# A change to a kernel

A Trainium2 kernel in raw Bass. Each change is traced through the code before it is run; then its result is given, and at the end why.

## The inputs

From the reference program:

~~~python
kernel_name = 'mk_rec_standalone_d1_rec_r8_d56f49'
~~~

The reference program's inputs, by name, type and shape:

~~~text
r_feature_vals: float32 [1024, 39]
r_feature_ids: int32 [1024, 39]
L0_rec_emb: float32 [125000, 16]
L0_rec_bias_emb: float32 [125000, 1]
L0_rec_cin_W0: float32 [200, 1521]
L0_rec_cin_b0: float32 [200]
L0_rec_cin_W1: float32 [200, 3900]
L0_rec_cin_b1: float32 [200]
L0_rec_cin_W2: float32 [200, 3900]
L0_rec_cin_b2: float32 [200]
L0_rec_dnn_W0: float32 [400, 624]
L0_rec_dnn_b0: float32 [400]
L0_rec_dnn_W1: float32 [400, 400]
L0_rec_dnn_b1: float32 [400]
L0_rec_fc_W: float32 [1, 800]
L0_rec_fc_b: float32 [1]
~~~

## The kernel

This version passes the check below. Parts that the changes do not touch are left out, as marked.

~~~python
from contextlib import ExitStack
import concourse.bass as bass
from concourse import mybir
P = 128
BATCH = 1024
FIELDS = 39
DIM = 16
VOCAB = 125000
EMB_COLS = DIM + 1
OUTS = 200
HID = 100
DNN = 400
TILES = BATCH // P
CHUNKS = TILES * DIM
SHIFTS = FIELDS // 2 + 1
PAIRS = SHIFTS * FIELDS
K_LAYER = [PAIRS, HID * FIELDS, HID * FIELDS]
KT = [-(-(k + 1) // P) for k in K_LAYER]
COL0 = [2 * OUTS * sum(KT[:n]) for n in range(3)]
QUARTER = 32
H_QUARTER = HID // 4
Q_COLS = QUARTER * KT[1]
GROUP = 4
DENSE_K = [FIELDS * DIM, DNN]
ROWS = [[P] * k for k in KT] + [[min(P, k - t) for t in range(0, k, P)] for k in DENSE_K]
FIRST, SECOND = 3, 4
DKT = len(ROWS[FIRST]) + len(ROWS[SECOND])
# ... lines 28 to 33 left out
AX_X = mybir.AxisListType.X
H_MAIN = 96
M_MAIN = 31
M_ALL = 60
XT_COLS = 64
ONE = FIELDS
# ... lines 40 to 47 stand in the diff
PRING, DRING, BANKS = 3, 4, 3
def layer_of(kind, g):
    return g // 2 if kind == "P" else 1 + g // 6
def tiles_of(kind, g):
    if kind == "P":
        return range(GROUP * (g % 2), min(GROUP * (g % 2) + GROUP, KT[0] if g < 2 else KT[1]))
    return range(2 * GROUP + GROUP * (g % 6), min(3 * GROUP + GROUP * (g % 6), KT[1]))
def present(i):
    if not isinstance(i, int):
# ... lines 57 to 60 left out
def p_num(i, k):
    if not isinstance(i, int):
        return i * 6 + k
    first = {-1: 0, 0: 2, CHUNKS - 1: 6 * (CHUNKS - 1) - 2, CHUNKS: 6 * CHUNKS - 6}
    return first.get(i, 6 * i) + k
def d_num(i, d):
    if not isinstance(i, int):
        return i * 12 + (d - 6)
    return d if i == 0 else 12 * i - 6 + d if i < CHUNKS else 12 * CHUNKS - 12 + d
def p_slot(i, k):
    return p_num(i, k) % PRING if isinstance(i, int) else k % PRING
def d_slot(i, d):
    return d_num(i, d) % DRING if isinstance(i, int) else (d + 2) % DRING
def d_bank(i, d):
    return d_num(i, d) % BANKS if isinstance(i, int) else d % BANKS
def some(n):
    return not isinstance(n, int) or n > 0
def rec_kernel(nc, x_store, vals, ids, table, w0_ab, w0_ba, w1, w2, d0, d0_b, d1, d1_b, fc_w, fc_b, out):
    with ExitStack() as ctx:
        def sb(name, shape, dt):
            return ctx.enter_context(nc.sbuf_tensor(name, shape, dt))
        def sem(name):
            return ctx.enter_context(nc.semaphore(name))
        W = sb("W", [P, 2 * OUTS * sum(KT)], F32R)
        xrep = sb("xrep", [P, 2, KT[1], P], F32)
        l0x = sb("l0x", [P, L0_SLOTS, P], F32)
        prod_p = sb("prod_p", [P, PRING, GROUP * P], F32)
        xhi_p = sb("xhi_p", [P, PRING, GROUP * P], F32R)
        xlo_p = sb("xlo_p", [P, PRING, GROUP * P], F32R)
        xhi_d = sb("xhi_d", [P, DRING, GROUP * P], F32R)
        xlo_d = sb("xlo_d", [P, DRING, GROUP * P], F32R)
        raw = sb("raw", [P, FIELDS * EMB_COLS], F32)
        xin = sb("xin", [P, DIM, XT_COLS], F32)
        xt = sb("xt", [P, DIM, 2, QUARTER], F32)
        val = sb("val", [P, TILES * FIELDS], F32)
        idi = sb("idi", [P, TILES * FIELDS], I32)
        idx = sb("idx", [P, FIELDS], I32)
        fbias = sb("fbias", [P, TILES * FIELDS], F32)
        ident = sb("ident", [P, P], F32)
        fcw = sb("fcw", [P, 2 * OUTS + DNN], F32)
        fcb = sb("fcb", [P, 1], F32)
        hbuf = [sb("hbuf1", [P, P], F32), sb("hbuf2", [P, P], F32)]
        hrep_s = [sb("hrep_s1", [P, P], F32), sb("hrep_s2", [P, P], F32)]
        acc_lo = sb("acc_lo", [P, 3, OUTS], F32)
# ... lines 105 to 112 stand in the diff
        neg = prod_p[:, 1, 0:TILES * FIELDS]
        both = xrep[:].rearrange("p b t n -> p (b t n)")
        raw0 = [both[:, n * KT[0] * OUTS:(n + 1) * KT[0] * OUTS].rearrange("p (k o) -> p k o", o=OUTS)
                for n in range(2)]
        dense_w = W[:, COL0[1]:COL0[1] + DKT * 2 * DNN].rearrange("p (k two o) -> p k two o", two=2, o=DNN)
        NK = len(ROWS[FIRST])
        at = COL0[1] + DKT * 2 * DNN
        dx_hi = [W[:, at + s * NK * P:at + (s + 1) * NK * P] for s in range(3)]
        at += 3 * NK * P
        dx_lo = [W[:, at + s * NK * P:at + (s + 1) * NK * P] for s in range(3)]
        assert at + 3 * NK * P <= COL0[2]
# ... lines 124 to 126 left out
        dense_bias = l0x[:].rearrange("p s n -> p (s n)")[:, 0:2 * DNN]
        even, uneven = [xrep[:, n, :, :].rearrange("p t n -> p (t n)") for n in range(2)]
        dx = [xin[:].rearrange("p d x -> p (d x)")[:, 0:NK * P], xt[:].rearrange("p d j s -> p (d j s)")[:, 0:NK * P]]
        dx += [uneven[:, k * NK * P:(k + 1) * NK * P] for k in range(6)]
        D0_AT, D1_AT = BLOCK_M * P, BLOCK_M * P + NK * DNN
        assert 2 * DNN <= D0_AT and D1_AT <= 3 * BLOCK_M * P and D1_AT + 2 * DNN <= KT[1] * P
        D_PIECES = [(0, 3, D0_AT), (3, NK, D0_AT + 3 * DNN), (NK, NK + 2, 0), (NK + 2, DKT, 3 * BLOCK_M * P)]
        def dense_raw(a, b, at):
            return even[:, at:at + (b - a) * DNN].rearrange("p (k o) -> p k o", o=DNN)
        dense_h = [prod_p[:, s, :] for s in range(2)]
        dense_spent = acc_lo[:].rearrange("p n o -> p (n o)")[:, 0:DNN]
        acc = [ctx.enter_context(nc.psum_tensor(f"acc{n}", [P, 512], F32)) for n in range(3)]
        hrep = [ctx.enter_context(nc.psum_tensor(f"hrep{n + 1}", [P, 4, P], F32)) for n in range(2)]
        prod_d = [ctx.enter_context(nc.psum_tensor(f"prod_d{n}", [P, GROUP * P], F32)) for n in range(BANKS)]
        def dram(name, shape):
            return nc.dram_tensor(name, shape, F32, kind="Internal").ap()
        xs = dram("xs", (CHUNKS, M_ALL, P))
        lin_ab = dram("lin_ab", (KT[0] * P, OUTS))
        lin_ba = dram("lin_ba", (KT[0] * P, OUTS))
# ... lines 146 to 150 left out
        s_w = [sem(f"weights_loaded{n}") for n in range(3)]
        s_pad = sem("pads_set")
        s_wsum = sem("w0_summed")
# ... lines 154 to 160 left out
        s_pairs = sem("first_pairs_laid_out")
        s_pt = sem("first_pairs_turned")
        s_l0c = sem("first_layer0_inputs")
# ... lines 164 to 172 left out
        s_l0x = sem("layer0_inputs_loaded")
        s_xblk = [sem(f"input_block{n}_loaded") for n in range(4)]
        s_prod_p = sem("p_products")
# ... lines 176 to 190 left out
        s_dx = [sem(f"dense_x_loaded{n}") for n in range(TILES)]
# ... lines 192 to 208 left out
        def weights(layer):
            return W[:, COL0[layer]:COL0[layer] + KT[layer] * 2 * OUTS].rearrange(
                "p (k two o) -> p k two o", two=2, o=OUTS)
        def raw_weights(layer, a, b):
            if layer == 0:
                return raw0[0][:, a:b, :]
            if a >= ODD:
                return odd[layer][:, a - ODD:b - ODD, :]
            return weights(layer)[:, a:b, 1, :].bitcast(F32)
        ODD = KT[1] - 3
        BLOCK_SEM = [32, 32, 32, 64]
# ... lines 220 to 226 stand in the diff
            return (0, CHUNKS + 1) if isinstance(i, int) and i == CHUNKS else (layer - 1, i + 2 - layer)
        W2_AT = {4: 0, 5: 1, 6: 2, 7: 3, 8: 4}
        W_NEEDED = [{("P", 0): 1},
                    {("D", 0): 2, ("P", 2): 3, ("D", 2): 4, ("D", 4): 5, ("D", 5): 6},
# ... lines 231 to 237 stand in the diff
            for q in range(4):
                rows = lin[layer][used * q:used * (q + 1), :]
                engine.dma_start(rows[0:full * QUARTER, :].rearrange("(t s) o -> s t o", s=QUARTER),
                                 src[QUARTER * q:QUARTER * (q + 1), 0:full, :]).then_inc(s_lin[layer], 16)
                engine.dma_start(rows[full * QUARTER:used, :],
                                 src[QUARTER * q:QUARTER * q + used - full * QUARTER, full, :]).then_inc(
                                     s_lin[layer], 16)
        def load_weights(engine, layer, src):
            engine.wait_ge(s_lin[layer], 16 * LIN_DMAS[layer])
            to, rest = raw_weights(layer, 0, ODD), odd[layer]
            rows = lin[layer].rearrange("(h m) o -> h m o", m=FIELDS)
            s = s_w[layer]
            engine.dma_start(to[0:H_MAIN, :, :], rows[0:H_MAIN, 0:ODD, :]).then_inc(s, 16)
            engine.dma_start(rest[0:H_MAIN, 0:2, :], rows[0:H_MAIN, ODD:LAST_T, :]).then_inc(s, 16)
            for e in range(3):
                engine.dma_start(to[H_MAIN:P, BLOCK_M * e:BLOCK_M * (e + 1), :],
                                 rows[QUARTER * e:QUARTER * (e + 1), M_MAIN:FIELDS, :]).then_inc(s, 16)
            for i in range(4):
                engine.dma_start(to[H_MAIN + i:P:4, SPARE:ODD, :],
                                 rows[H_MAIN + i, 0:QUARTER, :].rearrange("(j t) o -> j t o", t=4)).then_inc(s, 16)
            engine.dma_start(rest[H_MAIN:P - 4, 0, :],
                             rows[H_MAIN:HID, QUARTER:FIELDS, :].rearrange("i j o -> j i o")).then_inc(s, 16)
            bias = H_QUARTER * FIELDS
            engine.dma_start(rest[P - 4:P - 3, 0, :],
                             src[bias % QUARTER:bias % QUARTER + 1, bias // QUARTER, :]).then_inc(s, 16)
            engine.dma_start(rest[H_MAIN:P, 1, :], rows[64:H_MAIN, LAST_T, :]).then_inc(s, 16)
            engine.dma_start(rest[:, 2, :],
                             rows[0:64, LAST_T, :].unsqueeze(0).broadcast_to([2, 64, OUTS])).then_inc(s, 16)
        @block.sync
        def _(sp):
# ... lines 268 to 276 left out
            def store_rows(first, at, count, done):
                for q in range(4):
                    for j, n in ((0, QUARTER), (1, M_ALL - QUARTER)):
                        sp.dma_start(
                            xs[bass.ds(first + at, count), QUARTER * j:QUARTER * j + n,
                               QUARTER * q:QUARTER * (q + 1)].rearrange("d c b -> c d b"),
                            xt[QUARTER * q:QUARTER * q + n, at:at + count, j, :]).then_inc(done, 16)
# ... lines 284 to 286 left out
                store_rows(tile * DIM, 0, DIM, s_xs)
            def store_dense_inputs(tile):
                sp.wait_ge(s_xs, tile * 128 + 128)
                waited()
                sp.dma_start(dense_in[bass.ds(tile, 1), :, :].rearrange("k (d m) n -> (k d) m n", m=FIELDS),
                             xs[bass.ds(tile * DIM, DIM), 0:FIELDS, :]).then_inc(s_din, 16)
# ... lines 293 to 307 stand in the diff
                sp.dma_start(xrep[0:H_MAIN, buf, t0:t0 + n, :].rearrange("p t n -> p (t n)"),
                             field_rows(c, t0, n).partition_broadcast(H_MAIN)).then_inc(s_xblk[e], 16)
                if e < 3:
                    sp.dma_start(xrep[H_MAIN:P, buf, t0:t0 + BLOCK_M, :].rearrange("p t n -> p (t n)"),
                                 field_rows(c, M_MAIN, BLOCK_M).partition_broadcast(QUARTER)).then_inc(
                                     s_xblk[e], 16)
                else:
                    x = field_rows(c, 0, M_ALL)
                    sp.dma_start(xrep[H_MAIN:P, buf, SPARE:SPARE + 4, :].rearrange("p t n -> p (t n)"),
                                 bass.AP(tensor=x.tensor, offset=x.offset,
                                         ap=[[4 * P, 8], [0, 4], [1, 4 * P]])).then_inc(s_xblk[e], 16)
                    x = field_rows(c, QUARTER, M_ALL - QUARTER)
                    sp.dma_start(xrep[H_MAIN:P - 4, buf, SPARE + 4, :],
                                 bass.AP(tensor=x.tensor, offset=x.offset,
                                         ap=[[P, 7], [0, 4], [1, P]])).then_inc(s_xblk[e], 16)
                    sp.dma_start(xrep[H_MAIN:P, buf, SPARE + 5, :],
                                 field_rows(c, LAST_T, 1).partition_broadcast(QUARTER)).then_inc(s_xblk[e], 16)
            def step(i, buf):
                if not isinstance(i, int) or i + 2 <= LAST:
                    sp.wait_ge(s_prod_p, p_num(i, 1) + 1)
# ... lines 328 to 338 left out
                if full:
                    sp.wait_ge(s_prod_p, p_num(i, 5) + 1)
# ... lines 341 to 344 left out
                    waited()
                load_block(i + 1, buf, 3)
            sp.wait_ge(s_xt0, 1)
            store_rows(0, 0, EARLY, s_x0)
            sp.wait_ge(s_x0, 128)
            sp.wait_ge(s_wlo, W_DONE[0])
# ... lines 351 to 357 stand in the diff
                sp.wait_ge(s_xblk[e], BLOCK_SEM[e])
                load_block(1, 1, e)
            load_weights(sp, 2, w2)
            sp.wait_ge(s_xt, 1)
            store_rows(0, EARLY, DIM - EARLY, s_xs)
            store_dense_inputs(0)
            step(1, 0)
            with sp.Fori(0, TILES - 1) as k:
                for j in range(DIM):
# ... lines 367 to 370 left out
                    step(k * DIM + (j + 2), (j + 1) % 2)
            for i in range(2 + DIM * (TILES - 1), LAST):
                step(i, (i + 1) % 2)
            sp.dma_start(dense_bias[:, 0:DNN], d0_b.partition_broadcast(P)).then_inc(s_dbias, 16)
            sp.dma_start(dense_bias[:, DNN:2 * DNN], d1_b.partition_broadcast(P)).then_inc(s_dbias, 16)
            whole, rest = DENSE_K[0] // P, DENSE_K[0] % P
            def load_dense(tile):
                to = dx[tile].rearrange("p (t n) -> p t n", n=P)
                sp.dma_start(to[:, 0:whole, :],
                             dense_in[tile, 0:whole * P, :].rearrange("(t p) n -> p t n", p=P)).then_inc(s_dx[tile], 16)
                sp.dma_start(to[0:rest, whole, :], dense_in[tile, whole * P:DENSE_K[0], :]).then_inc(s_dx[tile], 16)
            sp.wait_ge(s_din, 16 * TILES)
# ... lines 383 to 385 left out
            for a, b, at in D_PIECES[0:2]:
                sp.dma_start(dense_raw(a, b, at), d0[:, a:b, :]).then_inc(s_draw[0], 16)
            sp.wait_ge(s_prod_p, p_num(LAST, 5) + 1)
            sp.wait_ge(s_prod_d, d_num(LAST, 11) + 1)
            for a, b, at in D_PIECES[2:4]:
                sp.dma_start(dense_raw(a, b, at), d1[:, a - NK:b - NK, :]).then_inc(s_draw[1], 16)
            sp.wait_ge(s_prod_p, p_num(CHUNKS, 5) + 1)
# ... lines 393 to 399 left out
        def _(pool):
            def waited():
                pool.sem_inc(s_mark, 1)
            def copy_idx(tile, nth):
                nc.gpsimd.tensor_copy(idx[:], idi[:, bass.ds(tile * FIELDS, FIELDS)]).then_inc(s_idx, 1)
                pool.wait_ge(s_idx, nth)
                waited()
            def gather(m):
                nc.gpsimd.indirect_dma_start(
                    out=raw[:, m * EMB_COLS:(m + 1) * EMB_COLS], out_offset=None, in_=table,
                    in_offset=bass.IndirectOffsetOnAxis(ap=idx[:, m:m + 1], axis=0)).then_inc(s_gather, 16)
            def scale(tile, reuse):
# ... lines 412 to 416 left out
                rows = raw[:].rearrange("p (m d) -> p d m", d=EMB_COLS)
                v = val[:, bass.ds(tile * FIELDS, FIELDS)]
                more = M_ALL - FIELDS
                nc.gpsimd.tensor_tensor(xin[:, :, 0:FIELDS], rows[:, 0:DIM, :],
                                        v.unsqueeze(1).broadcast_to([P, DIM, FIELDS]), ALU.mult).then_inc(s_xin, 1)
                nc.gpsimd.tensor_tensor(xin[:, :, FIELDS:M_ALL], rows[:, 0:DIM, 0:more],
                                        v[:, 0:more].unsqueeze(1).broadcast_to([P, DIM, more]),
                                        ALU.mult).then_inc(s_xin, 1)
                nc.gpsimd.tensor_tensor(fbias[:, bass.ds(tile * FIELDS, FIELDS)], rows[:, DIM, :], v,
                                        ALU.mult).then_inc(s_xin, 1)
                pool.wait_ge(s_xin, 3 * tile + 3)
# ... lines 428 to 438 stand in the diff
                elif k == 4:
                    l, count = spread_of(i, 2)
                    pool.wait_ge(s_hrep[l], count * 2 - 1)
                if some(n - 2):
# ... lines 443 to 450 stand in the diff
                                        ALU.mult).then_inc(s_prod_p, 1)
# ... lines 452 to 457 stand in the diff
                return [g for kind, g in step_order(i) if kind == "P"]
            def step(i, par, ahead, rows=()):
                mine = p_groups(i)
                for at, k in enumerate(mine):
                    for m in rows[at * len(rows) // len(mine):(at + 1) * len(rows) // len(mine)]:
                        gather(m)
                    if at + 1 < len(mine):
                        product(i, par, mine[at + 1])
                    elif ahead is not None:
# ... lines 467 to 476 left out
            nc.gpsimd.memset(ident[:], 0.0).then_inc(s_ident, 1)
            pool.wait_ge(s_ident, 1)
            nc.gpsimd.affine_select(out=ident[:], in_=ident[:], compare_op=ALU.not_equal, fill=1.0, base=0,
# ... lines 480 to 519 left out
            nc.gpsimd.memset(prod_p[:, 0:2, DNN:GROUP * P], 0.0).then_inc(s_dpad, 1)
            def dense_weights_low(n):
                a, b, at = D_PIECES[n]
                pool.wait_ge(s_dwhi, n + 1)
                nc.gpsimd.tensor_tensor(dense_w[:, a:b, 1, :], dense_raw(a, b, at),
                                        dense_w[:, a:b, 0, :].bitcast(F32), ALU.subtract).then_inc(s_dwlo, 1)
            dense_weights_low(0)
            dense_weights_low(1)
            for tile in range(TILES):
# ... lines 529 to 533 left out
                nc.gpsimd.tensor_tensor(dx_lo[s], dx[tile], dx_hi[s].bitcast(F32), ALU.subtract).then_inc(s_dxlo, 1)
        @block.tensor
        def _(pe):
            def split_tile(bank, hi, lo, w, first, last):
                pe.matmul(bank[:, 0:2 * OUTS], hi, w, start=first, stop=last, skip_group_check=True)
                return pe.matmul(bank[:, 0:OUTS], lo, w[:, 0:OUTS], start=False, stop=last, skip_group_check=True)
            def multiply(i, kind, g):
                layer, tiles = layer_of(kind, g), tiles_of(kind, g)
                c = i + 1 - layer
                if kind == "P":
                    pe.wait_ge(s_lo_p, p_num(i, g) + 1)
                    slot, hi_ring, lo_ring, done = p_slot(i, g), xhi_p, xlo_p, s_mm_p
                else:
                    pe.wait_ge(s_lo_d, d_num(i, g) + 1)
                    slot, hi_ring, lo_ring, done = d_slot(i, g), xhi_d, xlo_d, s_mm_d
                first, last = (kind, g) in (("P", 0), ("D", 0), ("D", 6)), (kind, g) in (("P", 1), ("P", 3), ("D", 11))
                bank = bank_of(layer, c)
                if first and bank is not acc[layer]:
                    pe.wait_ge(s_hbuf[0], CHUNKS)
                elif first and some(c):
                    pe.wait_ge((s_hbuf[0], s_hbuf[1], s_dot[2])[layer], c)
                if isinstance(i, int) and c == 0 and (kind, g) in W_NEEDED[layer]:
                    pe.wait_ge(s_wlo, W_NEEDED[layer][(kind, g)])
                for n, t in enumerate(tiles):
# ... lines 558 to 564 stand in the diff
                        mm = split_tile(bank, hi, lo, w, start, end)
                mm.then_inc(done, 1)
            def turn(l, c, i):
                pe.wait_ge(s_hbuf[l], c + 1)
                if not isinstance(c, int) or c > 0:
                    pe.wait_ge(s_prod_d, d_num(i, 5 + 6 * l) + 1)
                pe.transpose(hrep[l][:, 0, :], hbuf[l][:], ident[:]).then_inc(s_turn[l], 1)
            def turn_last():
                pe.wait_ge(s_hbuf[1], CHUNKS)
                pe.wait_ge(s_prod_d, d_num(LAST, 5) + 1)
                pe.transpose(hrep[0][:, 0, :], hbuf[1][:], ident[:]).then_inc(s_turn[0], 1)
            def step(i):
                layers = present(i)
                for kind, g in step_order(i):
                    multiply(i, kind, g)
                    if (kind, g) == ("D", 8) and layers == (1, 2):
                        turn_last()
                    if (kind, g) == ("P", 3) and 2 in layers and 0 in layers:
                        turn(0, i + 1, i)
                    if (kind, g) == ("D", 1) and isinstance(i, int) and i == 1:
                        turn(1, 0, 0)
# ... lines 586 to 600 stand in the diff
            multiply(0, "P", 0)
            multiply(0, "P", 1)
            multiply(0, "D", 0)
            multiply(0, "D", 1)
            multiply(0, "P", 2)
            multiply(0, "D", 2)
# ... lines 607 to 611 left out
            step(1)
            with pe.Fori(2, LAST - 1) as i:
                step(i)
            step(LAST - 1)
            step(LAST)
            step(CHUNKS)
            def dense_first(tile):
                bank, s = acc[1 + tile % 2], tile % 3
# ... lines 620 to 624 left out
                for t, rows in enumerate(ROWS[FIRST]):
                    hi, lo = dx_hi[s][0:rows, t * P:(t + 1) * P], dx_lo[s][0:rows, t * P:(t + 1) * P]
                    whi, wlo = dense_w[0:rows, t, 0, :], dense_w[0:rows, t, 1, :]
                    pe.matmul(bank[:, 0:DNN], hi, whi, start=t == 0, stop=False)
                    pe.matmul(bank[:, 0:DNN], hi, wlo, start=False, stop=False)
                    mm = pe.matmul(bank[:, 0:DNN], lo, whi, start=False, stop=t == NK - 1)
                mm.then_inc(s_da, 1)
            def dense_turn(tile):
# ... lines 633 to 635 left out
                for t in range(4):
                    mm = pe.transpose(prod_d[tile % 2][:, t * P:(t + 1) * P],
                                      dense_h[tile % 2][:, t * P:(t + 1) * P], ident[:])
                mm.then_inc(s_dt, 1)
            def dense_second(tile):
                bank, s = hrep[tile % 2][:].rearrange("p s n -> p (s n)"), tile % 2
# ... lines 642 to 644 left out
                for t, rows in enumerate(ROWS[SECOND]):
                    hi, lo = dh_hi[s][0:rows, t * P:(t + 1) * P], dh_lo[s][0:rows, t * P:(t + 1) * P]
                    whi, wlo = dense_w[0:rows, NK + t, 0, :], dense_w[0:rows, NK + t, 1, :]
                    pe.matmul(bank[:, 0:DNN], hi, whi, start=t == 0, stop=False)
                    pe.matmul(bank[:, 0:DNN], hi, wlo, start=False, stop=False)
                    mm = pe.matmul(bank[:, 0:DNN], lo, whi, start=False, stop=t == len(ROWS[SECOND]) - 1)
# ... lines 651 to 653 left out
            for tile in range(TILES):
# ... lines 655 to 657 left out
                if tile == TILES - 1:
# ... lines 659 to 661 left out
                if 1 <= tile < TILES - 1:
                    dense_turn(tile - 1)
            dense_turn(TILES - 1)
            dense_second(TILES - 2)
            dense_second(TILES - 1)
        @block.scalar
        def _(act):
# ... lines 669 to 685 stand in the diff
            def high(i, kind, g):
                cols = len(tiles_of(kind, g)) * P
                if kind == "P":
                    n, slot = p_num(i, g), p_slot(i, g)
                    act.wait_ge(s_prod_p, n + 1)
                    if some(n - (PRING - 1)):
                        act.wait_ge(s_mm_p, n - (PRING - 1))
                    nc.scalar.activation(xhi_p[:, slot, 0:cols], prod_p[:, slot, 0:cols], ACT.Copy).then_inc(s_hi_p, 1)
                else:
                    n, slot = d_num(i, g), d_slot(i, g)
# ... lines 696 to 698 left out
                    nc.scalar.activation(xhi_d[:, slot, 0:cols], prod_d[d_bank(i, g)][:, 0:cols],
# ... lines 700 to 709 left out
            def take(l, c):
# ... lines 711 to 713 left out
                nc.scalar.activation(hbuf[l][:, 0:H_MAIN], acc[l][:, 0:H_MAIN], ACT.Relu)
                nc.scalar.activation(hbuf[l][:, H_MAIN:P].rearrange("p (j i) -> p j i", i=4),
                                     acc[l][:, H_MAIN:HID].unsqueeze(1).broadcast_to([P, 8, 4]),
                                     ACT.Relu).then_inc(s_hbuf[l], 1)
            def spread(l, c, i):
                if l == 1 and isinstance(c, int) and c == LAST:
                    l = 0
                    act.wait_ge(s_turn[0], CHUNKS + 1)
                    act.wait_ge(s_prod_p, p_num(LAST, 3) + 1)
                else:
                    act.wait_ge(s_turn[l], c + 1)
                    if some(c):
                        act.wait_ge(s_prod_p, p_num(i, 3 + 2 * l) + 1)
                h = hrep[l][:, 0, :]
                nc.scalar.activation(hrep_s[l][0:H_MAIN, :], h[0:H_MAIN, :], ACT.Copy)
                nc.scalar.activation(hrep_s[l][H_MAIN:P, :], h[0:QUARTER, :], ACT.Copy).then_inc(s_hrep[l], 1)
# ... lines 730 to 733 left out
                nc.scalar.activation(hrep[l][0:P - 4, 1, :], h[0:P - 4, :], ACT.Copy).then_inc(s_hrep[l], 1)
            def p_groups_of(i):
                return [g for kind, g in step_order(i) if kind == "P"]
            def step(i):
# ... lines 738 to 776 left out
            def dense_weights_high(n):
                a, b, at = D_PIECES[n]
                act.wait_ge(s_draw[n // 2], 32)
                act.wait_ge(s_mm_p, p_num(LAST, 3) + 1)
                nc.scalar.activation(dense_w[:, a:b, 0, :], dense_raw(a, b, at), ACT.Copy).then_inc(s_dwhi, 1)
# ... lines 782 to 786 left out
            act.dma_start(lin_ab.rearrange("(t p) o -> p t o", p=P), w0_ab).then_inc(s_lin[0], 16)
# ... lines 788 to 827 left out
            for tile in range(TILES):
# ... lines 829 to 833 left out
                if tile + 3 < TILES:
# ... lines 835 to 838 left out
                nc.scalar.activation(dh_hi[tile % 2], prod_d[tile % 2][:], ACT.Copy).then_inc(s_dhhi, 1)
        @block.vector
        def _(dve):
            def table_rows(cols, to, nth):
                f, n = idf[:, cols], neg[:, cols]
                if nth > 0:
                    dve.wait_ge(s_ids, nth)
                nc.vector.tensor_copy(f, idi[:, cols]).then_inc(s_ids, 1)
                dve.wait_ge(s_ids, nth + 1)
                nc.vector.tensor_scalar(n, f, 0.0, float(VOCAB), ALU.is_lt, ALU.mult).then_inc(s_ids, 1)
# ... lines 849 to 851 left out
                nc.vector.tensor_scalar(to, f, 0.0, float(VOCAB - 1), ALU.max, ALU.min).then_inc(s_ids, 1)
            dve.wait_ge(s_ids_in, 16)
            table_rows(slice(0, FIELDS), idx[:], 0)
            table_rows(slice(0, TILES * FIELDS), idi[:], 4)
            for n in range(2):
                nc.vector.memset(raw0[n], 0.0)
            for layer in (1, 2):
                nc.vector.memset(odd[layer][H_MAIN:P, 0, :], 0.0)
            for buf in range(2):
                for t in (SPARE + 4, LAST_T):
                    nc.vector.memset(xrep[H_MAIN:P, buf, t, :], 1.0)
            assert 2 * KT[0] * OUTS <= (SPARE + 4) * P
# ... lines 864 to 869 stand in the diff
                v, more = val[:, 0:FIELDS], M_ALL - FIELDS
                nc.vector.tensor_tensor(xin[:, a:b, 0:FIELDS], rows[:, a:b, :],
                                        v.unsqueeze(1).broadcast_to([P, b - a, FIELDS]), ALU.mult).then_inc(done, 1)
                nc.vector.tensor_tensor(xin[:, a:b, FIELDS:M_ALL], rows[:, a:b, 0:more],
                                        v[:, 0:more].unsqueeze(1).broadcast_to([P, b - a, more]),
                                        ALU.mult).then_inc(done, 1)
            def first_biases():
                rows = raw[:].rearrange("p (m d) -> p d m", d=EMB_COLS)
                nc.vector.tensor_tensor(fbias[:, 0:FIELDS], rows[:, DIM, :], val[:, 0:FIELDS],
                                        ALU.mult).then_inc(s_xin, 1)
            def turn(a, b, done):
                nc.vector.transpose(xt[:, a:b, :, :].rearrange("p d j s -> p (d j) s"),
                                    xin[:, a:b, :].rearrange("p d (j s) -> p (d j) s", s=QUARTER)).then_inc(done, 1)
            def turn_inputs(tile):
                dve.wait_ge(s_xin, tile * 3 + 3)
# ... lines 885 to 916 stand in the diff
                l, spreads = spread_of(i, layer)
                if d % 6 == 0:
                    dve.wait_ge(s_hrep[l], spreads * 2)
                if d in (0, 2, 4):
                    dve.wait_ge(s_xblk[1 + d // 2], (i + 1) * BLOCK_SEM[1 + d // 2])
                if some(n - (BANKS - 1)):
                    dve.wait_ge(s_lo_d, n - (BANKS - 1))
                a, count = tiles[0], len(tiles)
                to = prod_d[d_bank(i, d)][:, 0:count * P].rearrange("p (t n) -> p t n", n=P)
                if d % 6 == 5:
                    h = hrep[l][:, 1:1 + count, :]
                else:
                    h = hrep[l][:, 3 - d % 6 // 2 if d % 6 < 4 else 0, :].unsqueeze(1).broadcast_to(
                        [P, count, P])
                nc.vector.tensor_tensor(to, h, xrep[:, (par + layer - 1) % 2, a:a + count, :],
                                        ALU.mult).then_inc(s_prod_d, 1)
            def low(i, d):
                n, slot, bank = d_num(i, d), d_slot(i, d), prod_d[d_bank(i, d)]
                count = len(tiles_of("D", d))
                dve.wait_ge(s_hi_d, n + 1)
                split = (count - 1 if d % 6 == 5 else count) * P
                op = nc.vector.tensor_tensor(xlo_d[:, slot, 0:split], bank[:, 0:split],
                                             xhi_d[:, slot, 0:split].bitcast(F32), ALU.subtract)
                if d % 6 == 5:
                    op = nc.vector.tensor_tensor(xhi_d[64:P, slot, split:split + P], bank[0:64, split:split + P],
                                                 xhi_d[0:64, slot, split:split + P].bitcast(F32), ALU.subtract)
                op.then_inc(s_lo_d, 1)
            def evacuate(layer, c):
                dve.wait_ge(s_acclo[layer], c + 1)
                bank = bank_of(layer, c)
# ... lines 947 to 950 left out
                nc.vector.scalar_tensor_tensor(
                    out=spent[:, 0:n], in0=bank[:, o:o + n], scalar=0.0, in1=fcw[:, f:f + n],
                    op0=ALU.max, op1=ALU.mult,
                    accum_out=part[:, bass.ds(c + layer * CHUNKS, 1)]).then_inc(s_dot[layer], 1)
            def d_groups(i):
                return [g for kind, g in step_order(i) if kind == "D"]
            def step(i, par, ahead):
                layers, mine = present(i), d_groups(i)
                for at, d in enumerate(mine):
                    if at + 2 < len(mine):
                        product(i, par, mine[at + 2])
                    elif at + 2 - len(mine) < len(ahead):
                        product(i + 1, 1 - par, ahead[at + 2 - len(mine)])
                    low(i, d)
                    if isinstance(i, int) and i == 1 and d in W2_AT:
                        split_weights(2, [W2_AT[d]])
                    if d == 3 and 1 in layers and not (isinstance(i, int) and i < 2):
# ... lines 968 to 970 left out
                    if d == 0 and isinstance(i, int) and i == 1:
                        evacuate(1, 0)
                    if d == 9 and 1 in layers and 0 in layers:
                        evacuate(1, i)
                    if d == 8 and layers == (1, 2):
                        evacuate(1, i)
                    if d == 6 and layers == (2,):
# ... lines 978 to 983 stand in the diff
            first_scale(0, EARLY, s_xin0)
            dve.wait_ge(s_xin0, 2)
# ... lines 986 to 997 stand in the diff
            split_weights(1, [2])
            product(0, 0, 0)
            product(0, 0, 1)
            product(0, 0, 2)
            low(0, 0)
# ... lines 1003 to 1015 left out
            step(1, 1, [0, 1])
            with dve.Fori(0, TILES - 1) as k:
                for j in range(DIM):
                    if j == 9:
                        turn_inputs(k + 1)
                    step(k * DIM + (j + 2), j % 2, [0, 1])
            for i in range(2 + DIM * (TILES - 1), CHUNKS):
                step(i, i % 2, d_groups(i + 1)[0:2])
            step(CHUNKS, 0, [])
            evacuate(2, LAST)
            dve.wait_ge(s_dbias, 32)
            def dense_first_sum(tile):
                bank = acc[1 + tile % 2][:, 0:DNN]
                dve.wait_ge(s_da, tile + 1)
                nc.vector.tensor_tensor(bank, bank, dense_bias[:, 0:DNN], ALU.add).then_inc(s_dasum, 1)
            def dense_hidden_low(tile):
                dve.wait_ge(s_dhhi, tile + 1)
                nc.vector.tensor_tensor(dh_lo[tile % 2], prod_d[tile % 2][:], dh_hi[tile % 2].bitcast(F32),
                                        ALU.subtract).then_inc(s_dhlo, 1)
            def dense_dot(tile):
                bank = hrep[tile % 2][:].rearrange("p s n -> p (s n)")[:, 0:DNN]
                dve.wait_ge(s_db, tile + 1)
                nc.vector.tensor_tensor(bank, bank, dense_bias[:, DNN:2 * DNN], ALU.add).then_inc(s_dbsum, 1)
# ... lines 1039 to 1051 left out
            dve.wait_ge(s_xin, 3 * TILES)
# ... lines 1053 to 1058 left out
            nc.vector.tensor_tensor(total[:, 0:T], sums[:, 0:T], sums[:, T:2 * T], ALU.add).then_inc(s_fin, 1)
# ... lines 1060 to 1062 left out
            nc.vector.tensor_tensor(total[:, 2 * T:3 * T], total[:, 0:T], total[:, T:2 * T], ALU.add).then_inc(s_fin, 1)
            dve.wait_ge(s_fin, 5)
            dense_dot(TILES - 1)
            dve.wait_ge(s_ddot, TILES)
            nc.vector.scalar_tensor_tensor(out=score[:], in0=total[:, 2 * T:3 * T], scalar=fcb[:, 0:1],
                                           in1=dense_part[:], op0=ALU.add, op1=ALU.add).then_inc(s_fin, 1)
def kernel(**inputs):
# ... lines 1070 to 1078 left out
    field = np.arange(FIELDS)
# ... lines 1080 to 1115 left out
~~~

## The check

Each version is built for the chip and then run in the instruction-level simulator with its race detector on. The run must end, and the outputs must be finite and agree with the reference within bounds. A version can fail by a data race, a semaphore race, a deadlock, NaN or inf, wrong values, a read of memory that it has not written, or a refusal by the build. The simulator fills memory that was never written with NaN and refuses most reads of bytes that still belong to an earlier tile. The race detector takes semaphore waits and drains, with what follows from them, as order. Queue order serves between TensorE's matmuls and transposes, except in the row-tile case below; on another engine it does not order a compute instruction's write after an earlier compute instruction's read, whatever the distance. It also counts as data races, when nothing orders them, two engines on one PSUM bank and 32-partition quadrant, reads included; two matmuls from different row tiles of one tiling mode into one bank and quadrant; and two Pool instructions in which different Q7 cores both read or both write the same 16 partitions, the cores being counted from each operand's start partition. A wait on an engine's compute instruction covers its earlier compute instructions. Most reads of SBUF or PSUM bytes last written under another tensor's name are refused, padding included.

## Change 1, to the kernel above

~~~diff
--- before.py
+++ after.py
@@ -40,8 +40,10 @@
 BLOCK_M = 8
 LAST_T = KT[1] - 1
 SPARE = 24
-L0_ROWS = 3 * FIELDS
-L0_SLOTS = KT[0] + 1
+A_MAIN, A_REST = 32, FIELDS - 32
+L0_MAIN, L0_WHOLE = 5, 18
+L0_SLOTS = KT[0] + 4
+L0_LOW = 64
 ORDER = [("P", 0), ("D", 0), ("D", 1), ("P", 1), ("D", 2), ("D", 3), ("P", 2), ("D", 4), ("D", 5), ("P", 3),
          ("D", 6), ("D", 7), ("P", 4), ("D", 8), ("D", 9), ("P", 5), ("D", 10), ("D", 11)]
 LAST = CHUNKS - 1
@@ -105,8 +107,7 @@
         spent = sb("spent", [P, OUTS], F32)
         part = sb("part", [P, 3 * CHUNKS], F32)
         dense_part = sb("dense_part", [P, TILES], F32)
-        sums = sb("sums", [P, 4 * TILES], F32)
-        total = sb("total", [P, 3 * TILES], F32)
+        sums, total = raw[:, 0:4 * TILES], raw[:, 4 * TILES:7 * TILES]
         score = sb("score", [P, TILES], F32)
         odd = [None, sb("odd1", [P, 3, OUTS], F32), sb("odd2", [P, 3, OUTS], F32)]
         idf = prod_p[:, 0, 0:TILES * FIELDS]
@@ -220,7 +221,7 @@
         PIECES = [[(0, KT[0])]] + 2 * [[(8, 16), (0, 8), (16, 24), (24, ODD), (ODD, KT[1])]]
         W_DONE = [1, 6, 11]
         LIN_DMAS = [2, 8, 8]
-        W_DMAS = [7, 13, 13]
+        W_DMAS = [15, 13, 13]
         def bank_of(layer, c):
             return acc[0] if layer == 2 and isinstance(c, int) and c == LAST else acc[layer]
         def spread_of(i, layer):
@@ -231,7 +232,7 @@
                     {("D", 6): 7, ("P", 4): 8, ("D", 8): 9, ("D", 10): 10, ("D", 11): 11}]
         def pairs(c):
             return xrep[:, 1, :, :].rearrange("p t n -> p (t n)")[
-                :, c * L0_SLOTS * L0_ROWS:(c + 1) * L0_SLOTS * L0_ROWS].rearrange("p (s r) -> p s r", r=L0_ROWS)
+                :, c * L0_SLOTS * P:(c + 1) * L0_SLOTS * P].rearrange("p (s r) -> p s r", r=P)
         def rows_of_weights(engine, layer, src):
             used = H_QUARTER * FIELDS
             full = used // QUARTER
@@ -293,15 +294,19 @@
             def field_rows(c, at, count):
                 return xs[bass.ds(c, 1), at:at + count, :].rearrange("c m n -> (c m n)")
             def load_layer0(c):
-                for j in range(3):
-                    x = field_rows(c, 0, M_ALL)
-                    sp.dma_start(l0x[FIELDS * j:FIELDS * (j + 1), 0, :],
-                                 bass.AP(tensor=x.tensor, offset=x.offset, ap=[[P, FIELDS], [1, P]])).then_inc(
-                                     s_l0x, 16)
-                    x = field_rows(c, KT[0] * j, FIELDS)
-                    sp.dma_start(l0x[FIELDS * j:FIELDS * (j + 1), 1:L0_SLOTS, :],
-                                 bass.AP(tensor=x.tensor, offset=x.offset,
-                                         ap=[[P, FIELDS], [P, KT[0]], [1, P]])).then_inc(s_l0x, 16)
+                def load(at, count, slots, field, ap):
+                    x = field_rows(c, field, 1)
+                    sp.dma_start(l0x[at:at + count, slots, :].rearrange("p s n -> p (s n)"),
+                                 bass.AP(tensor=x.tensor, offset=x.offset, ap=ap)).then_inc(s_l0x, 16)
+                load(0, P, slice(KT[0], KT[0] + 1), 0, [[0, 4], [P, A_MAIN], [1, P]])
+                for j in range(4):
+                    load(A_MAIN * j, A_MAIN, slice(0, L0_MAIN), L0_MAIN * j, [[P, A_MAIN], [1, L0_MAIN * P]])
+                for step, slot in ((P, L0_MAIN), (0, KT[0] + 1)):
+                    load(0, L0_WHOLE * A_REST, slice(slot, slot + 1), A_MAIN, [[step, L0_WHOLE], [P, A_REST], [1, P]])
+                for at in (0, L0_LOW):
+                    load(at, 2 * A_REST, slice(KT[0] - 1, KT[0]), A_MAIN + L0_WHOLE, [[P, 2], [P, A_REST], [1, P]])
+                    slot = KT[0] + 2 + at // L0_LOW
+                    load(at, 2 * A_REST, slice(slot, slot + 1), A_MAIN, [[0, 2], [P, A_REST], [1, P]])
             def load_block(c, buf, e):
                 n = min(BLOCK_M, M_MAIN - BLOCK_M * e)
                 t0 = BLOCK_M * e
@@ -351,7 +356,7 @@
             for e in (1, 2, 0, 3):
                 load_block(0, 0, e)
             rows_of_weights(sp, 2, w2)
-            sp.wait_ge(s_pt, 4)
+            sp.wait_ge(s_pt, 6)
             sp.wait_ge(s_prod_p, p_num(0, 1) + 1)
             load_layer0(2)
             for e in (1, 2, 0, 3):
@@ -428,11 +433,10 @@
                 waited()
             def product(i, par, k):
                 n, layer, tiles = p_num(i, k), layer_of("P", k), tiles_of("P", k)
-                if k == 0:
-                    if isinstance(i, int) and i < 1:
-                        pool.wait_ge(s_l0c, (i + 2) * 2)
-                    else:
-                        pool.wait_ge(s_l0x, i * 96)
+                if k < 2 and isinstance(i, int) and i < 1:
+                    pool.wait_ge(s_l0c, (i + 1) * 3 + 2 + k)
+                elif k == 0:
+                    pool.wait_ge(s_l0x, i * 176)
                 elif k == 2:
                     pool.wait_ge(s_hrep[0], (i + 1) * 2 - 1)
                     pool.wait_ge(s_xblk[0], (i + 1) * 32)
@@ -443,8 +447,13 @@
                     pool.wait_ge(s_lo_p, n - 2)
                 a, count = tiles[0], len(tiles)
                 to = prod_p[:, p_slot(i, k), 0:count * P].rearrange("p (t n) -> p t n", n=P)
-                if layer == 0:
-                    one, many = l0x[:, 0, :], l0x[:, 1 + a:1 + a + count, :]
+                if k == 1:
+                    nc.gpsimd.tensor_tensor(to, l0x[:, KT[0]:L0_SLOTS - 1, :], l0x[:, a:a + count, :], ALU.mult)
+                    nc.gpsimd.tensor_tensor(prod_p[:, p_slot(i, k), count * P:(count + 1) * P], l0x[:, L0_SLOTS - 1, :],
+                                            l0x[:, KT[0] - 1, :], ALU.mult).then_inc(s_prod_p, 1)
+                    return
+                if k == 0:
+                    one, many = l0x[:, KT[0], :], l0x[:, a:a + count, :]
                 else:
                     one, many = hrep_s[spread_of(i, layer)[0]][:], xrep[:, (par + layer - 1) % 2, a:a + count, :]
                 nc.gpsimd.tensor_tensor(to, one.unsqueeze(1).broadcast_to([P, count, P]), many,
@@ -452,6 +461,10 @@
             def low(i, k):
                 n, slot, cols = p_num(i, k), p_slot(i, k), len(tiles_of("P", k)) * P
                 pool.wait_ge(s_hi_p, n + 1)
+                if k == 1:
+                    rows = xhi_p[:, slot, cols - P:cols]
+                    nc.gpsimd.tensor_tensor(rows, prod_p[:, slot, cols:cols + P], rows.bitcast(F32), ALU.subtract)
+                    cols -= P
                 nc.gpsimd.tensor_tensor(xlo_p[:, slot, 0:cols], prod_p[:, slot, 0:cols],
                                         xhi_p[:, slot, 0:cols].bitcast(F32), ALU.subtract).then_inc(s_lo_p, 1)
             def p_groups(i):
@@ -558,7 +571,7 @@
                     w = W[:, COL0[layer] + t * 2 * OUTS:COL0[layer] + (t + 1) * 2 * OUTS]
                     hi, lo = hi_ring[:, slot, n * P:(n + 1) * P], lo_ring[:, slot, n * P:(n + 1) * P]
                     start, end = first and n == 0, last and t == tiles[-1]
-                    if layer > 0 and t == LAST_T:
+                    if t == KT[layer] - 1:
                         mm = pe.matmul(bank[:, 0:2 * OUTS], hi, w, start=start, stop=end,
                                        skip_group_check=True)
                     else:
@@ -586,15 +599,15 @@
                     if (kind, g) == ("D", 10) and 1 in layers and 0 in layers:
                         turn(1, i, i)
             def first_inputs(c, banks):
-                pe.wait_ge(s_pairs, 2 * c + 2)
+                pe.wait_ge(s_pairs, c + 1)
                 for n in range(L0_SLOTS):
-                    t = pe.transpose(banks[n // 4][0:L0_ROWS, n % 4 * P:(n % 4 + 1) * P], pairs(c)[:, n, :], ident[:])
-                    if n % 4 == 3:
+                    t = pe.transpose(banks[n // 4][:, n % 4 * P:(n % 4 + 1) * P], pairs(c)[:, n, :], ident[:])
+                    if n % 4 == 3 or n == L0_SLOTS - 1:
                         t.then_inc(s_pt, 1)
             pe.wait_ge(s_ident, 2)
             pe.wait_ge(s_pad, 1)
-            first_inputs(0, (prod_d[0], prod_d[1]))
-            first_inputs(1, (prod_d[2], acc[2]))
+            first_inputs(0, (prod_d[0], prod_d[1], acc[1]))
+            first_inputs(1, (prod_d[2], acc[2], hrep[1][:].rearrange("p s n -> p (s n)")))
             multiply(-1, "P", 0)
             multiply(-1, "P", 1)
             turn(0, 0, -1)
@@ -669,17 +682,21 @@
             def load_layer0_weights():
                 act.wait_ge(s_lin[0], 16 * LIN_DMAS[0])
                 act.wait_ge(s_pad, 1)
+                def load(to, src):
+                    act.dma_start(to, src).then_inc(s_w[0], 16)
                 for to, src in zip(raw0, (lin_ab, lin_ba)):
-                    for j in range(3):
-                        n = min(KT[0], SHIFTS - KT[0] * j)
-                        act.dma_start(to[FIELDS * j:FIELDS * (j + 1), 0:n, :],
-                                      src[KT[0] * FIELDS * j:KT[0] * FIELDS * j + n * FIELDS, :].rearrange(
-                                          "(t a) o -> a t o", a=FIELDS)).then_inc(s_w[0], 16)
-                act.dma_start(raw0[0][L0_ROWS:L0_ROWS + 1, 0, :], lin_ab[PAIRS:PAIRS + 1, :]).then_inc(s_w[0], 16)
+                    rows = src[0:PAIRS, :].rearrange("(s a) o -> s a o", a=FIELDS)
+                    for j in range(4):
+                        load(to[A_MAIN * j:A_MAIN * (j + 1), 0:L0_MAIN, :],
+                             rows[L0_MAIN * j:L0_MAIN * (j + 1), 0:A_MAIN, :].rearrange("t a o -> a t o"))
+                    load(to[0:L0_WHOLE * A_REST, L0_MAIN, :], rows[0:L0_WHOLE, A_MAIN:FIELDS, :])
+                    for at in (0, L0_LOW):
+                        load(to[at:at + 2 * A_REST, KT[0] - 1, :], rows[L0_WHOLE:SHIFTS, A_MAIN:FIELDS, :])
+                load(raw0[0][P - 1:P, L0_MAIN, :], lin_ab[PAIRS:PAIRS + 1, :])
             def split_weights(layer, n):
                 a, b = PIECES[layer][n]
                 if layer == 0:
-                    act.wait_ge(s_wsum, 1)
+                    act.wait_ge(s_wsum, 2)
                 else:
                     act.wait_ge(s_w[layer], 16 * W_DMAS[layer])
                 nc.scalar.activation(weights(layer)[:, a:b, 0, :], raw_weights(layer, a, b), ACT.Copy).then_inc(s_whi, 1)
@@ -864,6 +881,12 @@
             for l in range(2):
                 nc.vector.memset(hrep[l][H_MAIN:P, 1, :], 1.0)
             nc.vector.memset(l0x[H_MAIN:P, :, :], 1.0)
+            for slot in (KT[0] - 1, L0_SLOTS - 2):
+                nc.vector.memset(l0x[0:H_MAIN, slot, :], 1.0)
+            nc.vector.memset(l0x[:, L0_SLOTS - 1, :], 0.0)
+            for c in range(2):
+                nc.vector.memset(pairs(c)[:, L0_MAIN:L0_SLOTS - 1, :], 1.0)
+                nc.vector.memset(pairs(c)[:, L0_SLOTS - 1, :], 0.0)
             nc.vector.memset(xin[:, :, M_ALL:XT_COLS], 0.0).then_inc(s_pad, 1)
             def first_scale(a, b, done):
                 rows = raw[:].rearrange("p (m d) -> p d m", d=EMB_COLS)
@@ -885,32 +908,45 @@
                 dve.wait_ge(s_xs, tile * 128)
                 turn(0, DIM, s_xt)
             def lay_out_pairs(c):
-                to = pairs(c).rearrange("p s (j a) -> p s j a", a=FIELDS)
-                x = xin[:, c, 0:M_ALL]
-                nc.vector.tensor_copy(to[:, 0, :, :], x[:, 0:FIELDS].unsqueeze(1).broadcast_to(
-                    [P, 3, FIELDS])).then_inc(s_pairs, 1)
-                nc.vector.tensor_copy(to[:, 1:L0_SLOTS, :, :], bass.AP(
-                    tensor=x.tensor, offset=x.offset,
-                    ap=[x.ap[0], [1, KT[0]], [KT[0], 3], [1, FIELDS]])).then_inc(s_pairs, 1)
+                x = xin[:, c, :]
+                def copy(to, first, *steps):
+                    return nc.vector.tensor_copy(to, bass.AP(
+                        tensor=x.tensor, offset=x[:, first:first + 1].offset,
+                        ap=[x.ap[0], [steps[0], to.shape[1]], [steps[1], to.shape[2]], [1, to.shape[3]]]))
+                main = pairs(c).rearrange("p s (j a) -> p s j a", a=A_MAIN)
+                rest = pairs(c)[:, :, 0:L0_WHOLE * A_REST].rearrange("p s (j a) -> p s j a", a=A_REST)
+                both = pairs(c).rearrange("p s (n r) -> p s n r", r=L0_LOW)[:, :, :, 0:2 * A_REST]
+                copy(main[:, 0:L0_MAIN, :, :], 0, 1, L0_MAIN)
+                copy(main[:, KT[0]:KT[0] + 1, :, :], 0, 0, 0)
+                copy(rest[:, L0_MAIN:KT[0] - 1, :, :], A_MAIN, 0, 1)
+                copy(rest[:, KT[0] + 1:KT[0] + 2, :, :], A_MAIN, 0, 0)
+                for n in range(2):
+                    copy(both[:, KT[0] - 1:KT[0], n, :].rearrange("p s (j a) -> p s j a", a=A_REST),
+                         A_MAIN + L0_WHOLE, 0, 1)
+                    slot = KT[0] + 2 + n
+                    op = copy(both[:, slot:slot + 1, n, :].rearrange("p s (j a) -> p s j a", a=A_REST), A_MAIN, 0, 0)
+                op.then_inc(s_pairs, 1)
             def first_layer0(c, banks):
                 if c > 0:
                     dve.wait_ge(s_prod_p, 2 * c)
                 for n, bank in enumerate(banks):
-                    dve.wait_ge(s_pt, 2 * c + n + 1)
-                    nc.vector.tensor_copy(l0x[0:L0_ROWS, 4 * n:4 * n + 4, :].rearrange("p s n -> p (s n)"),
-                                          bank[0:L0_ROWS, :]).then_inc(s_l0c, 1)
+                    count = min(4, L0_SLOTS - 4 * n)
+                    dve.wait_ge(s_pt, 3 * c + n + 1)
+                    nc.vector.tensor_copy(l0x[:, 4 * n:4 * n + count, :].rearrange("p s n -> p (s n)"),
+                                          bank[:, 0:count * P]).then_inc(s_l0c, 1)
             def split_weights(layer, pieces):
                 for n in pieces:
                     a, b = PIECES[layer][n]
                     done = W_DONE[layer] - len(PIECES[layer]) + n + 1
                     dve.wait_ge(s_whi, done)
                     src, hi, lo = raw_weights(layer, a, b), weights(layer)[:, a:b, 0, :], weights(layer)[:, a:b, 1, :]
-                    if layer > 0 and a == ODD:
-                        nc.vector.tensor_tensor(lo[64:P, 2, :], hi[64:P, 2, :].bitcast(F32),
-                                                hi[64:P, 2, :].bitcast(F32), ALU.subtract)
-                        nc.vector.tensor_tensor(lo[0:64, 2, :], src[0:64, 2, :], hi[0:64, 2, :].bitcast(F32),
+                    if b == KT[layer]:
+                        m = b - a - 1
+                        nc.vector.tensor_tensor(lo[64:P, m, :], hi[64:P, m, :].bitcast(F32),
+                                                hi[64:P, m, :].bitcast(F32), ALU.subtract)
+                        nc.vector.tensor_tensor(lo[0:64, m, :], src[0:64, m, :], hi[0:64, m, :].bitcast(F32),
                                                 ALU.subtract)
-                        src, hi, lo = src[:, 0:2, :], hi[:, 0:2, :], lo[:, 0:2, :]
+                        src, hi, lo = src[:, 0:m, :], hi[:, 0:m, :], lo[:, 0:m, :]
                     nc.vector.tensor_tensor(lo, src, hi.bitcast(F32), ALU.subtract).then_inc(s_wlo, 1)
             def product(i, par, d):
                 n, layer, tiles = d_num(i, d), layer_of("D", d), tiles_of("D", d)
@@ -978,6 +1014,9 @@
                         evacuate(2, i - 2)
             dve.wait_ge(s_w[0], 16 * W_DMAS[0])
             nc.vector.tensor_tensor(raw0[0], raw0[0], raw0[1], ALU.add).then_inc(s_wsum, 1)
+            dve.wait_ge(s_wsum, 1)
+            minus = raw0[0][0:L0_LOW, KT[0] - 1, :]
+            nc.vector.tensor_scalar(minus, minus, -1.0, None, ALU.mult).then_inc(s_wsum, 1)
             split_weights(0, [0])
             dve.wait_ge(s_small, 16)
             dve.wait_ge(s_gather, 16 * FIELDS)
@@ -986,12 +1025,12 @@
             lay_out_pairs(0)
             turn(0, EARLY, s_xt0)
             lay_out_pairs(1)
-            first_layer0(0, (prod_d[0], prod_d[1]))
+            first_layer0(0, (prod_d[0], prod_d[1], acc[1]))
             first_scale(EARLY, DIM, s_xin)
             first_biases()
             dve.wait_ge(s_xin, 3)
             turn(EARLY, DIM, s_xt)
-            first_layer0(1, (prod_d[2], acc[2]))
+            first_layer0(1, (prod_d[2], acc[2], hrep[1][:].rearrange("p s n -> p (s n)")))
             split_weights(1, [0, 1])
             dve.wait_ge(s_fc, 32)
             evacuate(0, 0)
~~~

### Trace

1. Hunks in order.
   - Constants: `L0_SLOTS` goes from 8 to 11 (`KT[0]` = 7, since 780 pairs plus bias is 781 rows). `A_REST` is 7 and `L0_LOW` is 64.
   - `sums` and `total` become slices of `raw`.
   - `W_DMAS[0]` is 15.
   - `pairs(c)` is 11 slots of 128 in xrep buffer 1.
   - `load_layer0` has new DMAs on `s_l0x`.
   - The sync wait on `s_pt` becomes 6.
   - Pool `product`: new `s_l0c`/`s_l0x` counts and two instructions for k=1.
   - Pool `low`: k=1 rewrites the last tile of `xhi_p`.
   - PE: one matmul for layer 0's last tile, three banks per `first_inputs`, adding acc[1] and hrep[1].
   - Scalar: layer-0 weight DMAs, and `s_wsum` 2.
   - Vector: pads, `lay_out_pairs`, `first_layer0`, `split_weights`, and a negation of weight rows.

2. Space. The tiles in bytes per partition: W 110400, xrep 31744, l0x 5632, prod_p 6144, xhi_p+xlo_p 12288, xhi_d+xlo_d 16384, raw 2652, xin+xt 8192, val+idi+fbias 3744, idx 156, ident 512, fcw+fcb 3204, hbuf+hrep_s 2048, acc_lo 2400, spent 800, part 1536, dense_part+score 64, odd 4800. The sum is 212700. The Trainium skill's SBUF page gives about 208 KiB usable. It fits by about 130 bytes before padding; 32-byte rounding adds 36 (raw, idx, fcb). PSUM stays at 8 banks.

3. `sums, total = raw[:, 0:32], raw[:, 32:56]`. Who still reads raw? The last reader is Pool's scaling of tile 7, counted by `s_xin`. `turn_inputs(7)` waits `s_xin` ≥ 24 on the vector engine, long before the final sums. The first writes of `sums` are in left-out lines, but they follow that wait if they stand in the tail. The tensor name is the same, so no foreign bytes are read.

4. Counts.
   - `load_layer0` issues 1+4+2+4 = 11 DMAs, 176, matching `i * 176`.
   - Weights are 2·(4+1+2)+1 = 15, matching `W_DMAS[0]`.
   - PE raises `s_pt` at n = 3, 7, 10, so 3 per chunk and 6 in all; the vector waits 3c+n+1.
   - `s_l0c` rises 3 per chunk. `(i+1)*3+2+k` gives 2, 3, 5, 6. With 2 banks copied, slots 0..7 are there, and k=0 uses 0..3 and 7. With 3, slots 8..10 are there for k=1.
   - `s_wsum` gets two increments, with a vector wait of 1 between them.
   All agree, and no cycle appears: `first_layer0(1)` waits `s_prod_p` ≥ 2, which of the copies needs only the first three.

5. Does hrep[1] as a scratch bank destroy the pad ones? The memset sets `hrep[l][H_MAIN:P, 1, :]` to 1.0. Chunk 1's slots 8, 9, 10 land in hrep[1] columns 0..383, so slot 9 covers index 1. Later `spread` rewrites only rows 0..123. Rows 124..127 then hold columns 124..127 of `pairs(1)` slot 9, set by `memset(pairs(c)[:, L0_MAIN:L0_SLOTS - 1, :], 1.0)`. The ones come back by the transpose. Order: PE waits `s_pad` before writing, and `turn(1, 0, 0)` waits `s_hbuf[1]`, which follows layer-1 products issued after `first_layer0(1)`. acc[1] is next restarted by ("D", 0), whose operands come after `first_layer0(0)`. Closed.

6. Pairs and xrep. `pairs(1)` ends at 2816 of 3968 columns; the buffer's memsets at slots 28 and 30 start at 3584. Buffer 1 is reloaded only after `s_pt` 6. The memsets before the copies are covered by the wait on `s_xin0`, whose increments come from later vector instructions. Highest xin column read: 32+18+1+6 = 57, below 60.

7. Pool ring order. `product` k=1 writes all 512 columns of a prod_p slot after `s_lo_p` ≥ n-2, so low(n-3) is done, and high with it. Its increment sits on the second instruction, which covers the first. `low` rewrites `xhi_p` after `s_hi_p`, and PE waits `s_lo_p`, raised on the following instruction. All Pool operands start at partition 0, so the Q7 cores keep to their own partitions. No race here.

8. Layout of tiles 0 to 5. Tile t<5, group j, row a pairs field a with field 5j+t+a; the weights use `rows[5j:5j+5, 0:32]` as "t a o -> a t o". They match. Tile 5 rows are (shift, a) for 18 shifts, and row 127 is 1·1 with the bias from `raw0[0][P - 1:P, L0_MAIN, :]`. They match.

9. Tile 6, which now gets one matmul. The split needs two row blocks: rows 0..13 must carry hi(p), and rows 64..77 must carry p − hi(p), where p = x_a·x_b. Weights sit at both blocks; rows 0..63 are negated by `minus`, and `lo[64:P, m, :]` is zero. Does each block get its value?
   - `low` computes `prod_p[:, slot, cols:cols + P] - rows`, where `rows` holds hi of slot 9 × slot 6 and the minuend is slot 10 × slot 6.
   - Rows 0..13: slot 10 is 0, slot 9 is x_a, slot 6 is x_b. The result is −hi(p), and times −w gives hi(p)·w. Right.
   - Rows 64..77: slot 10 is x_a and slot 6 is x_b, so the minuend is p. What is slot 9 there?

10. Writers of slot 9, rows 64..77. In `load_layer0`, `slot = KT[0] + 2 + at // L0_LOW` gives slot 9 for at=0 (rows 0..13) and slot 10 for at=64 (rows 64..77). Slot 9 is not loaded at 64. In `lay_out_pairs`, `slot = KT[0] + 2 + n` with `both[:, slot:slot + 1, n, :]` fills slot 9's lower block and slot 10's upper block only. The rest of slot 9 keeps the memset 1.0, carried through the transpose, and later DMAs leave it. So slot 9 at rows 64..77 is 1.0.

11. Consequence. `to = l0x[:, KT[0]:L0_SLOTS - 1, :] * l0x[:, a:a + count, :]` gives 1·x_b there, and `high` copies cols = 384 columns, so xhi rows 64..77 are hi(x_b). `low` leaves p − hi(x_b) instead of p − hi(p). Tile 6 therefore adds p·w + (hi(p) − hi(x_b))·w up to small terms: hi(p) + p − hi(x_b) replaces hi(p) + (p − hi(p)). The excess hi(p) − hi(x_b) is no rounding remainder but a full-size input, on 14 pair rows, in every chunk and batch row. It then passes through Relu to layers 1 and 2. Values stay finite.

12. Remaining places. `split_weights` uses `src[0:64]` and `hi[0:64]` in matching quadrants. `minus` is in place behind its wait. The single matmul keeps `stop` on t = 6. None repairs step 11.

13. Weighing. Synchronisation, space and legality close. The one fault is deterministic: slot 9's upper block holds ones where x_a is needed, so 14 low-part rows are wrong. The forecast is finite wrong values; the doubt is the size of the error against bounds that are not printed.

Verdict before the run: it gives wrong values (chance of passing: 10 in 100).

### Result

The version failed with a data race.

~~~text
RaceCondition: Single-core race (core 0)
WRITE(l0x) without proper synchronization with prior op WRITE(l0x) which is DVE instruction #19, but this WRITE is only synchronized with DVE instructions through #7.
Prior Instruction I-5772 : DVE Memset out=[dt.float32@l0x_set+135168:[[1408, 32], [1, 1408]]] mode=Const constant=1065353216 
Current Instruction I-5775 : DVE Memset out=[dt.float32@l0x_set+1280:[[1408, 128], [1, 128]]] mode=Const constant=0 
~~~

## Trying a fix

The message names two vector memsets. The prior one, DVE #19, is `nc.vector.memset(l0x[H_MAIN:P, :, :], 1.0)`: 32 partitions, all 1408 columns. The current one writes zeros to 128 columns from byte 1280 per partition on while synchronised only through #7; that is slot 10, `l0x[:, L0_SLOTS - 1, :]`. They overlap on partitions 96 to 127 with no wait between them. The added zero memset set it off. A repair must order or separate the writes; stopping the ones at slot 9 makes them disjoint and needs no wait. The other new memsets are disjoint. The value fault of steps 9 to 11 also stands: slot 9 lacks x_a at rows 64 to 77, both in `lay_out_pairs` and in `load_layer0`. The latter's extra DMA raises 176 to 192.

~~~diff
--- before.py
+++ after.py
@@ -306,5 +306,5 @@
                 for at in (0, L0_LOW):
                     load(at, 2 * A_REST, slice(KT[0] - 1, KT[0]), A_MAIN + L0_WHOLE, [[P, 2], [P, A_REST], [1, P]])
-                    slot = KT[0] + 2 + at // L0_LOW
+                for at, slot in ((0, KT[0] + 2), (L0_LOW, KT[0] + 2), (L0_LOW, KT[0] + 3)):
                     load(at, 2 * A_REST, slice(slot, slot + 1), A_MAIN, [[0, 2], [P, A_REST], [1, P]])
             def load_block(c, buf, e):
@@ -437,5 +437,5 @@
                     pool.wait_ge(s_l0c, (i + 1) * 3 + 2 + k)
                 elif k == 0:
-                    pool.wait_ge(s_l0x, i * 176)
+                    pool.wait_ge(s_l0x, i * 192)
                 elif k == 2:
                     pool.wait_ge(s_hrep[0], (i + 1) * 2 - 1)
@@ -881,5 +881,5 @@
             for l in range(2):
                 nc.vector.memset(hrep[l][H_MAIN:P, 1, :], 1.0)
-            nc.vector.memset(l0x[H_MAIN:P, :, :], 1.0)
+            nc.vector.memset(l0x[H_MAIN:P, 0:L0_SLOTS - 1, :], 1.0)
             for slot in (KT[0] - 1, L0_SLOTS - 2):
                 nc.vector.memset(l0x[0:H_MAIN, slot, :], 1.0)
@@ -924,6 +924,6 @@
                     copy(both[:, KT[0] - 1:KT[0], n, :].rearrange("p s (j a) -> p s j a", a=A_REST),
                          A_MAIN + L0_WHOLE, 0, 1)
-                    slot = KT[0] + 2 + n
-                    op = copy(both[:, slot:slot + 1, n, :].rearrange("p s (j a) -> p s j a", a=A_REST), A_MAIN, 0, 0)
+                    op = copy(both[:, KT[0] + 2:KT[0] + 3 + n, n, :].rearrange("p s (j a) -> p s j a", a=A_REST),
+                              A_MAIN, 0, 0)
                 op.then_inc(s_pairs, 1)
             def first_layer0(c, banks):
~~~

The ones now cover slots 0 to 9 and the zeros slot 10, so no memset of `l0x` meets another. Slot 9 holds x_a in both row blocks, so `low` leaves p − hi(p) at rows 64 to 77. `load_layer0` issues 1+4+2+2+3 = 12 DMAs, 192 per chunk, as the wait now counts. No space is added. The remaining risk is a further race in the new preamble or in left-out lines; passing is likelier than not. Chance of passing: 77 in 100.

The patched version failed with a data race.

~~~text
RaceCondition: Single-core race (core 0)
WRITE(raw) without proper synchronization with prior op WRITE(raw) that updates rows_gathered to 5008, but this WRITE only waited on rows_gathered >= 4992. The prior op is SDMA packets on SWDGE queue 0 (qPoolDynamic) engines 0,1,2,3,4,5,6,7,8,9,10,11,12,13,14,15 (#312 on engine 0).
Prior Instruction I-3070 :  PL DMACopy out=[dt.float32@raw_set:[[663, 128], [1, 17]]] in=[dt.float32@table_set:[[17, 125000], [1, 17]], dt.int32@idx_set:[[39, 128], [1, 1]], R[Pool_last_index_3068]] queue=qPoolDynamic mode=Copy oob_is_err=True cce_op=AluOpType.bypass single_packet=False ant_dge_precooked=False  update:S[rows_gathered]+=16
Current Instruction I-8988 : DVE TensorReduce wait:S[inputs_scaled]>=24 out=[dt.float32@raw_set:[[663, 128], [1, 24]]] in=[dt.float32@part_set:[[384, 128], [16, 24], [1, 16]]] op=AluOpType.add axis=AxisListType.X  update:S[final_step]++1
~~~

### A second try, on top of the first

The first try's fault is gone; the run shows one that it hid. Prior op: the Pool gather of `raw[:, 0:17]` that raises `rows_gathered` to 5008, the 313th gather. Current op: the vector reduction of `part` into 24 columns, `sums` inside `raw`. Its `dve.wait_ge(s_xin, 3 * TILES)`, 24, proves only `rows_gathered` 4992, which is 8 tiles of 39 gathers. So Pool gathers again after tile 7, likely from left-out loop code, and step 3's end of `raw`'s life is wrong. The line `sums, total = raw[...]` set it off. Further gathers are uncounted in print, so a wait cannot be sized. `spent` has 200 columns, is written by the same `scalar_tensor_tensor` instructions as `part`, and is likely idle after `evacuate(2, LAST)`; the order that reading `part` needs covers it.

~~~diff
--- before.py
+++ after.py
@@ -108,5 +108,5 @@
         part = sb("part", [P, 3 * CHUNKS], F32)
         dense_part = sb("dense_part", [P, TILES], F32)
-        sums, total = raw[:, 0:4 * TILES], raw[:, 4 * TILES:7 * TILES]
+        sums, total = spent[:, 0:4 * TILES], spent[:, 4 * TILES:7 * TILES]
         score = sb("score", [P, TILES], F32)
         odd = [None, sb("odd1", [P, 3, OUTS], F32), sb("odd2", [P, 3, OUTS], F32)]
~~~

`sums` and `total` take 56 of the 200 columns of `spent`, so no space is added and no gather reaches them. The reduction must already follow the last `evacuate`, whose one instruction writes both `spent` and `part`, and dense dots have `dense_spent`. The risk lies in a left-out tail line that writes `spent` or in the values of layer 0, checked only now; both look unlikely. Chance of passing: 86 in 100.

The patched version passed the check.

The run confirms that `spent` can hold both; the patched version was not run on a chip. The patch cures the fault and gives up nothing of the change. That `spent` is idle at the tail was a guess at left-out lines. The slot 9 edits passed with the rest and were not tested alone. The first try misread one number: the 1280 in the first message counts fp32 elements, so slot 10 starts at byte 5120 of a partition, not at byte 1280.

## Why change 1 failed

For the two memsets the rule is the check's: queue order on the Vector engine does not order two overlapping writes. Before the change one memset alone padded `l0x`, so no other memset overlapped it.

For `raw` the rule is that a wait covers what its count follows and nothing later. `s_xin` at 24 follows the scaling of tile 7 and so the gathers that it used; it does not show that the bytes of a gather issued after them have landed. Before the change `sums` and `total` had tensors of their own, so a late gather touched no result.

A chip would likely not be harmed by the memsets. By the Trainium skill's VectorE page, an instruction whose output starts in another quadrant than the last output into the same memory is held until earlier Vector instructions finish. The first new memset, on `l0x[0:H_MAIN, slot, :]`, starts in quadrant 0 after one starting in quadrant 3, so it is held, and the slot-10 write follows it. The page calls this a model; not run on a chip.

The trace in hindsight. No step visited the new `l0x` pad memsets against the old one. Step 6 checked those on `pairs(c)` and the xrep buffer only, and step 13 then wrote "Synchronisation, space and legality close". The partitions and slots of each pair of memsets on `l0x`, set side by side, would have shown the overlap.

Step 3 looked for the last reader of `raw`, but new data in a buffer must also follow its last writer. It took `s_xin` ≥ 24 as the end, and the second run shows a gather after that. Comparing the number of gathers issued with the number that the scaling waits for would have shown it, but the lines that issue the late gather are left out of the print; step 3 should have named that as open.

Steps 9 to 11 hold on recount. That wrong result was not run by itself, since a race came first; the patched version fills the block in `load_layer0` and `lay_out_pairs`. Step 13 was false in calling it "The one fault": it would show only at the final comparison, while the first race stops the run during setup and the second at the final sums.

To carry over. When a change adds a memset to a buffer that an older memset already pads, intersect their partitions and slots: two overlapping writes on the Vector engine with no wait or drain between them count as a race for this checker, and setup code is met before any wrong value. When a change moves results into a used buffer, look for its last writer as well as its last reader, prefetches included.
